# Extra Pool work and a scratch tile in the neighbour-gather loop of the attention stage

A Trainium2 kernel in raw Bass, reviewed for correctness before it was run.

## The reference

~~~python
import numpy as np
import jax
import jax.numpy as jnp
def _softmax(x, axis=-1):
    return jax.nn.softmax(x, axis=axis)
def _gelu(x):
    return jax.nn.gelu(x, approximate=True)
def _silu(x):
    return jax.nn.silu(x)
def _sigmoid(x):
    return jax.nn.sigmoid(x)
def _layernorm(x, axis=-1, eps=1e-05):
    m = jnp.mean(x, axis=axis, keepdims=True)
    v = jnp.var(x, axis=axis, keepdims=True)
    return (x - m) / jnp.sqrt(v + eps)
def _scatter_add(tgt, idx, src, axis=0):
    return tgt.at[idx].add(src)
def _segment_sum(src, seg, n):
    return jax.ops.segment_sum(src, seg, n)
kernel_name = 'mk_gnn_ffn_d2_gnn_r8_84a425'
def setup_inputs(seed: int=0):
    np.random.seed(seed)
    _w = jnp.asarray
    def _rec_inputs():
        import jax
        import jax.numpy as jnp
        _gk = jax.random.key(seed)
        x = -0.0002117 + 1 * jax.random.normal(jax.random.fold_in(_gk, 1), (12500, 256), jnp.float32)
        src = jax.random.randint(jax.random.fold_in(_gk, 2), (200000,), 0, 12500, jnp.int32)
        dst = jax.random.randint(jax.random.fold_in(_gk, 3), (200000,), 0, 12500, jnp.int32)
        _o = jnp.argsort(dst, stable=True)
        src = src[_o]
        dst = dst[_o]
        edge_weight = jax.random.uniform(jax.random.fold_in(_gk, 13), (200000,), jnp.float32, 0.0, 1)
        return (x, src, dst, edge_weight)
    x, src, dst, edge_weight = _rec_inputs()
    def _L0_gnn_setup():
        import jax, jax.numpy as jnp
        import numpy as np
        N_NODES = 12500
        N_EDGES = 400000
        IN_FEATS = 256
        OUT_FEATS = 256
        key = jax.random.key(seed)
        k1, k2, k3, k4, k5, k6 = jax.random.split(key, 6)
        features = jax.random.normal(k1, (N_NODES, IN_FEATS), dtype=jnp.float32)
        edge_src = jax.random.randint(k2, (N_EDGES,), 0, N_NODES, dtype=jnp.int64)
        edge_dst = jnp.sort(jax.random.randint(k3, (N_EDGES,), 0, N_NODES, dtype=jnp.int64))
        edge_weight = jax.random.uniform(k4, (N_EDGES,), dtype=jnp.float32)
        bound = 1.0 / np.sqrt(IN_FEATS)
        W = jax.random.uniform(k5, (OUT_FEATS, IN_FEATS), dtype=jnp.float32, minval=-bound, maxval=bound)
        b = jax.random.uniform(k6, (OUT_FEATS,), dtype=jnp.float32, minval=-bound, maxval=bound)
        return {'features': features, 'edge_src': edge_src, 'edge_dst': edge_dst, 'edge_weight': edge_weight, 'W': W, 'b': b}
    _L0_gnn_all = _L0_gnn_setup()
    _L0_gnn_in = {k: v for k, v in _L0_gnn_all.items() if k in ('W', 'b')}
    del _L0_gnn_all
    def _L0_ffn_setup():
        import math
        import jax, jax.numpy as jnp
        import numpy as np
        CAPACITY_FACTOR = 1.25
        key = jax.random.key(seed)
        ks = jax.random.split(key, 5)
        B, L, D, F, E = (8, 1024, 256, 1024, 8)
        h = jax.random.normal(ks[0], (B, L, D), dtype=jnp.float32)
        gate_w = jax.random.normal(ks[1], (D, E), dtype=jnp.float32) * 0.02
        gate_b = jnp.zeros((E,), dtype=jnp.float32)
        w1 = jax.random.normal(ks[2], (E, D, F), dtype=jnp.float32) * (1.0 / math.sqrt(D))
        b1 = jnp.zeros((E, F), dtype=jnp.float32)
        w2 = jax.random.normal(ks[3], (E, F, D), dtype=jnp.float32) * (1.0 / math.sqrt(F))
        b2 = jnp.zeros((E, D), dtype=jnp.float32)
        return {'h': h, 'gate_w': gate_w, 'gate_b': gate_b, 'w1': w1, 'b1': b1, 'w2': w2, 'b2': b2}
    _L0_ffn_all = _L0_ffn_setup()
    _L0_ffn_in = {k: v for k, v in _L0_ffn_all.items() if k in ('gate_w', 'gate_b', 'w1', 'b1', 'w2', 'b2')}
    del _L0_ffn_all
    def _L1_gnn_setup():
        import jax, jax.numpy as jnp
        import numpy as np
        N = 12500
        NNZ = 400000
        IN_DIM = 256
        OUT_DIM = 256
        BN_EPS = 1e-05
        key = jax.random.key(seed)
        ks = jax.random.split(key, 6)
        x = jax.random.normal(ks[0], (N, IN_DIM), dtype=jnp.float32)
        A_indices = jax.random.randint(ks[1], (2, NNZ), 0, N, dtype=jnp.int64)
        A_values = jax.random.uniform(ks[2], (NNZ,), dtype=jnp.float32)
        W = jax.random.normal(ks[3], (IN_DIM, OUT_DIM), dtype=jnp.float32) / np.sqrt(IN_DIM)
        bias = jax.random.normal(ks[4], (OUT_DIM,), dtype=jnp.float32) * 0.02
        gamma = jnp.ones((OUT_DIM,), dtype=jnp.float32)
        beta = jnp.zeros((OUT_DIM,), dtype=jnp.float32)
        return {'x': x, 'A_indices': A_indices, 'A_values': A_values, 'A_shape': N, 'W': W, 'bias': bias, 'gamma': gamma, 'beta': beta}
    _L1_gnn_all = _L1_gnn_setup()
    _L1_gnn_in = {k: v for k, v in _L1_gnn_all.items() if k in ('W', 'bias', 'gamma', 'beta')}
    del _L1_gnn_all
    def _L1_ffn_setup():
        import jax, jax.numpy as jnp
        import numpy as np
        B, N, D = (16, 512, 256)
        NUM_EXPERTS, TOP_K, HEADS = (4, 2, 4)
        N_EDGES = 131072
        LN_EPS = 1e-05
        def _layernorm(x, g, b):
            mu = x.mean(-1, keepdims=True)
            var = ((x - mu) ** 2).mean(-1, keepdims=True)
            return (x - mu) * jax.lax.rsqrt(var + LN_EPS) * g + b
        def _forward(x, edge_index, W_gat, att_src, att_dst, b_gat, ln_gamma, ln_beta, W1, b1, W2, b2):
            Bc, Nc, Dc = x.shape
            M = Bc * Nc
            x_flat = x.reshape(M, Dc)
            h = (x_flat @ W_gat).reshape(M, HEADS, NUM_EXPERTS)
            loops = jnp.arange(M, dtype=edge_index.dtype)
            src = jnp.concatenate([edge_index[0], loops])
            dst = jnp.concatenate([edge_index[1], loops])
            a_src = (h * att_src).sum(-1)
            a_dst = (h * att_dst).sum(-1)
            e = jax.nn.leaky_relu(a_src[src] + a_dst[dst], negative_slope=0.2)
            e_max = jax.ops.segment_max(e, dst, num_segments=M)
            ee = jnp.exp(e - e_max[dst])
            denom = jax.ops.segment_sum(ee, dst, num_segments=M)
            alpha = ee / (denom[dst] + 1e-16)
            msg = h[src] * alpha[:, :, None]
            agg = jax.ops.segment_sum(msg, dst, num_segments=M).reshape(M, HEADS * NUM_EXPERTS) + b_gat
            scores = _layernorm(agg, ln_gamma, ln_beta).reshape(M, HEADS, NUM_EXPERTS).mean(1)
            scores = scores.reshape(Bc, Nc, NUM_EXPERTS)
            topk_s, topk_i = jax.lax.top_k(scores, TOP_K)
            w = jax.nn.softmax(topk_s, axis=-1)
            out = jnp.zeros_like(x)
            for ei in range(NUM_EXPERTS):
                g = jnp.where(topk_i == ei, w, 0.0).sum(-1)
                hh = jax.nn.gelu(x @ W1[ei] + b1[ei], approximate=False)
                out = out + g[..., None] * (hh @ W2[ei] + b2[ei])
            return out
        key = jax.random.key(seed)
        ks = jax.random.split(key, 8)
        s = 0.05
        return {'x': jax.random.normal(ks[0], (B, N, D), jnp.float32), 'W_gat': jax.random.normal(ks[1], (D, HEADS * NUM_EXPERTS), jnp.float32) * s, 'att_src': jax.random.normal(ks[2], (HEADS, NUM_EXPERTS), jnp.float32) * s, 'att_dst': jax.random.normal(ks[3], (HEADS, NUM_EXPERTS), jnp.float32) * s, 'b_gat': jnp.zeros((HEADS * NUM_EXPERTS,), jnp.float32), 'ln_gamma': jnp.ones((HEADS * NUM_EXPERTS,), jnp.float32), 'ln_beta': jnp.zeros((HEADS * NUM_EXPERTS,), jnp.float32), 'W1': jax.random.normal(ks[4], (NUM_EXPERTS, D, 2 * D), jnp.float32) * s, 'b1': jnp.zeros((NUM_EXPERTS, 2 * D), jnp.float32), 'W2': jax.random.normal(ks[5], (NUM_EXPERTS, 2 * D, D), jnp.float32) * s, 'b2': jnp.zeros((NUM_EXPERTS, D), jnp.float32), 'edge_index': jax.random.randint(ks[6], (2, N_EDGES), 0, B * N, jnp.int32)}
    _L1_ffn_all = _L1_ffn_setup()
    _L1_ffn_in = {k: v for k, v in _L1_ffn_all.items() if k in ('W_gat', 'att_src', 'att_dst', 'b_gat', 'ln_gamma', 'ln_beta', 'W1', 'b1', 'W2', 'b2', 'edge_index')}
    del _L1_ffn_all
    return {'x': x, 'src': src, 'dst': dst, 'edge_weight': edge_weight, 'L0_gnn_W': _L0_gnn_in['W'], 'L0_gnn_b': _L0_gnn_in['b'], 'L0_ffn_gate_w': _L0_ffn_in['gate_w'], 'L0_ffn_gate_b': _L0_ffn_in['gate_b'], 'L0_ffn_w1': _L0_ffn_in['w1'], 'L0_ffn_b1': _L0_ffn_in['b1'], 'L0_ffn_w2': _L0_ffn_in['w2'], 'L0_ffn_b2': _L0_ffn_in['b2'], 'L1_gnn_W': _L1_gnn_in['W'], 'L1_gnn_bias': _L1_gnn_in['bias'], 'L1_gnn_gamma': _L1_gnn_in['gamma'], 'L1_gnn_beta': _L1_gnn_in['beta'], 'L1_ffn_W_gat': _L1_ffn_in['W_gat'], 'L1_ffn_att_src': _L1_ffn_in['att_src'], 'L1_ffn_att_dst': _L1_ffn_in['att_dst'], 'L1_ffn_b_gat': _L1_ffn_in['b_gat'], 'L1_ffn_ln_gamma': _L1_ffn_in['ln_gamma'], 'L1_ffn_ln_beta': _L1_ffn_in['ln_beta'], 'L1_ffn_W1': _L1_ffn_in['W1'], 'L1_ffn_b1': _L1_ffn_in['b1'], 'L1_ffn_W2': _L1_ffn_in['W2'], 'L1_ffn_b2': _L1_ffn_in['b2'], 'L1_ffn_edge_index': _L1_ffn_in['edge_index']}
def reference(x, src, dst, edge_weight, L0_gnn_W, L0_gnn_b, L0_ffn_gate_w, L0_ffn_gate_b, L0_ffn_w1, L0_ffn_b1, L0_ffn_w2, L0_ffn_b2, L1_gnn_W, L1_gnn_bias, L1_gnn_gamma, L1_gnn_beta, L1_ffn_W_gat, L1_ffn_att_src, L1_ffn_att_dst, L1_ffn_b_gat, L1_ffn_ln_gamma, L1_ffn_ln_beta, L1_ffn_W1, L1_ffn_b1, L1_ffn_W2, L1_ffn_b2, L1_ffn_edge_index):
    import jax
    import jax.numpy as jnp
    def _L0_gnn_ref(features, edge_src, edge_dst, edge_weight, W, b):
        import jax, jax.numpy as jnp
        import numpy as np
        N_NODES = 12500
        N_EDGES = 400000
        IN_FEATS = 256
        OUT_FEATS = 256
        msgs = features[edge_src] * edge_weight[:, None]
        agg = jax.ops.segment_sum(msgs, edge_dst, num_segments=N_NODES, indices_are_sorted=True)
        return jnp.einsum('ni,oi->no', agg, W) + b
    def _L0_ffn_ref(h, gate_w, gate_b, w1, b1, w2, b2):
        import math
        import jax, jax.numpy as jnp
        import numpy as np
        CAPACITY_FACTOR = 1.25
        B, L, D = h.shape
        E = gate_w.shape[1]
        T = B * L
        C = max(1, math.ceil(CAPACITY_FACTOR * T / E))
        x = h.reshape(T, D)
        logits = x @ gate_w + gate_b
        probs = jax.nn.softmax(logits, axis=-1)
        idx = jnp.argmax(probs, axis=-1)
        prb = jnp.take_along_axis(probs, idx[:, None], axis=1)[:, 0]
        one_hot = jax.nn.one_hot(idx, E, dtype=jnp.float32)
        pos = (jnp.cumsum(one_hot, axis=0) * one_hot).sum(-1).astype(jnp.int32) - 1
        kept = pos < C
        pos_safe = jnp.where(kept, pos, C)
        buf = jnp.zeros((E, C, D), dtype=h.dtype).at[idx, pos_safe].set(x, mode='drop')
        hmid = jax.nn.relu(jnp.einsum('ecd,edf->ecf', buf, w1) + b1[:, None, :])
        ybuf = jnp.einsum('ecf,efd->ecd', hmid, w2) + b2[:, None, :]
        pos_g = jnp.minimum(pos, C - 1)
        y_tok = ybuf[idx, pos_g] * (prb * kept)[:, None]
        y = y_tok.reshape(B, L, D)
        y = jnp.nan_to_num(y, nan=0.0, posinf=10000.0, neginf=-10000.0)
        return y
    def _L1_gnn_ref(x, A_indices, A_values, A_shape, W, bias, gamma, beta):
        import jax, jax.numpy as jnp
        import numpy as np
        N = 12500
        NNZ = 400000
        IN_DIM = 256
        OUT_DIM = 256
        BN_EPS = 1e-05
        h = jnp.einsum('nd,df->nf', x, W)
        row, col = (A_indices[0], A_indices[1])
        gathered = A_values[:, None] * h[col]
        agg = jax.ops.segment_sum(gathered, row, num_segments=A_shape)
        h = agg + bias
        mean = jnp.mean(h, axis=0)
        var = jnp.mean(jnp.square(h - mean), axis=0)
        h = (h - mean) * jax.lax.rsqrt(var + BN_EPS) * gamma + beta
        return jax.nn.relu(h)
    def _L1_ffn_ref(x, W_gat, att_src, att_dst, b_gat, ln_gamma, ln_beta, W1, b1, W2, b2, edge_index):
        import jax, jax.numpy as jnp
        import numpy as np
        B, N, D = (16, 512, 256)
        NUM_EXPERTS, TOP_K, HEADS = (4, 2, 4)
        N_EDGES = 131072
        LN_EPS = 1e-05
        def _layernorm(x, g, b):
            mu = x.mean(-1, keepdims=True)
            var = ((x - mu) ** 2).mean(-1, keepdims=True)
            return (x - mu) * jax.lax.rsqrt(var + LN_EPS) * g + b
        def _forward(x, edge_index, W_gat, att_src, att_dst, b_gat, ln_gamma, ln_beta, W1, b1, W2, b2):
            Bc, Nc, Dc = x.shape
            M = Bc * Nc
            x_flat = x.reshape(M, Dc)
            h = (x_flat @ W_gat).reshape(M, HEADS, NUM_EXPERTS)
            loops = jnp.arange(M, dtype=edge_index.dtype)
            src = jnp.concatenate([edge_index[0], loops])
            dst = jnp.concatenate([edge_index[1], loops])
            a_src = (h * att_src).sum(-1)
            a_dst = (h * att_dst).sum(-1)
            e = jax.nn.leaky_relu(a_src[src] + a_dst[dst], negative_slope=0.2)
            e_max = jax.ops.segment_max(e, dst, num_segments=M)
            ee = jnp.exp(e - e_max[dst])
            denom = jax.ops.segment_sum(ee, dst, num_segments=M)
            alpha = ee / (denom[dst] + 1e-16)
            msg = h[src] * alpha[:, :, None]
            agg = jax.ops.segment_sum(msg, dst, num_segments=M).reshape(M, HEADS * NUM_EXPERTS) + b_gat
            scores = _layernorm(agg, ln_gamma, ln_beta).reshape(M, HEADS, NUM_EXPERTS).mean(1)
            scores = scores.reshape(Bc, Nc, NUM_EXPERTS)
            topk_s, topk_i = jax.lax.top_k(scores, TOP_K)
            w = jax.nn.softmax(topk_s, axis=-1)
            out = jnp.zeros_like(x)
            for ei in range(NUM_EXPERTS):
                g = jnp.where(topk_i == ei, w, 0.0).sum(-1)
                hh = jax.nn.gelu(x @ W1[ei] + b1[ei], approximate=False)
                out = out + g[..., None] * (hh @ W2[ei] + b2[ei])
            return out
        return _forward(x, edge_index, W_gat, att_src, att_dst, b_gat, ln_gamma, ln_beta, W1, b1, W2, b2)
    edge_index = jnp.stack([src, dst])
    x = x + _L0_gnn_ref(_layernorm(x, axis=-1), src, dst, edge_weight, L0_gnn_W, L0_gnn_b)
    x = x + _L0_ffn_ref(_layernorm(x, axis=-1)[None], L0_ffn_gate_w, L0_ffn_gate_b, L0_ffn_w1, L0_ffn_b1, L0_ffn_w2, L0_ffn_b2)[0]
    x = x + _L1_gnn_ref(_layernorm(x, axis=-1), edge_index, edge_weight, 12500, L1_gnn_W, L1_gnn_bias, L1_gnn_gamma, L1_gnn_beta)
    x = x + _L1_ffn_ref(_layernorm(x, axis=-1)[None], L1_ffn_W_gat, L1_ffn_att_src, L1_ffn_att_dst, L1_ffn_b_gat, L1_ffn_ln_gamma, L1_ffn_ln_beta, L1_ffn_W1, L1_ffn_b1, L1_ffn_W2, L1_ffn_b2, L1_ffn_edge_index)[0]
    return x
_drawn_inputs = setup_inputs
def setup_inputs(seed=0):
    import zlib
    import numpy as np
    out = dict(_drawn_inputs(seed))
    spreads = {'L0_ffn_gate_b': (0.0, 0.1),
     'L0_ffn_b1': (0.0, 0.508),
     'L0_ffn_b2': (0.0, 0.421),
     'L1_gnn_gamma': (1.0, 0.2),
     'L1_gnn_beta': (0.0, 0.1),
     'L1_ffn_b_gat': (0.0, 0.1),
     'L1_ffn_ln_gamma': (1.0, 0.2),
     'L1_ffn_ln_beta': (0.0, 0.1),
     'L1_ffn_b1': (0.0, 0.1),
     'L1_ffn_b2': (0.0, 0.1)}
    factors = {'L1_gnn_bias': 64.0, 'L1_ffn_att_dst': 9.001}
    for name, (base, spread) in spreads.items():
        noise = np.random.default_rng([zlib.crc32(name.encode()), seed]).standard_normal(out[name].shape)
        drawn = base * np.exp(spread * noise) if base else spread * noise
        out[name] = jnp.asarray(drawn.astype(out[name].dtype))
    for name, factor in factors.items():
        out[name] = (out[name] * factor).astype(out[name].dtype)
    return out
~~~

## The kernel before

This version passed the check below.

Parts that the change does not touch are left out, as marked.

~~~python
import concourse.bass as bass
from concourse import mybir
from contextlib import ExitStack
from collections import namedtuple
F32, I32, BF16, U16 = mybir.dt.float32, mybir.dt.int32, mybir.dt.bfloat16, mybir.dt.uint16
ALU, ACT, AX = mybir.AluOpType, mybir.ActivationFunctionType, mybir.AxisListType
P = 128
N, D = 12500, 256
TILES = -(-N // P)
NPAD = TILES * P
BUCKETS = TILES + 1
GROUP = 7
GROUPS = TILES // GROUP
QUAD = 4
QUADS = -(-TILES // QUAD)
KEEP = 10 * GROUP
EDGES, GEDGES = 200000, 131072
LANES = 16
HALF = LANES // 2
BANKS, RING = 8, 4
FILLED = -(-EDGES // P)
ECH = -(-FILLED // LANES) * LANES
GCH = GEDGES // P
GREC = GCH + TILES
GBLOCKS = 33
GWIDE = GREC // GBLOCKS
EROWS = -(-ECH // P) * P
EPAIRS = -(-(-(-EDGES // P) + TILES) // LANES) * LANES
EBLK = -(-EPAIRS // P)
EXPERTS, CAP, HID = 8, -(-5 * N // (4 * 8)), 1024
SLOTS = 2048
GEXP, GHID, HEADS = 4, 512, 4
LN_EPS = BN_EPS = 1e-5
CTL = {n: i * EBLK * P for i, n in enumerate(("tile", "slot", "upto", "through"))}
CGROUPS = ECH // BANKS
# ... lines 36 to 40 left out
class Stage:
    def __init__(self, nc):
        self.nc, self.ctx, self.sems = nc, ExitStack(), []
    def sb(self, name, shape, dt):
        return self.ctx.enter_context(self.nc.sbuf_tensor(f"{name}_{self.nc.next_id()}", shape, dt))
    def ps(self, name, shape, dt=F32):
        return self.ctx.enter_context(self.nc.psum_tensor(f"{name}_{self.nc.next_id()}", shape, dt))
    def sem(self, name):
        s = self.nc.alloc_semaphore(f"{name}_{self.nc.next_id()}")
# ... lines 50 to 74 left out
def load_tiles(nc, eng, q, first, regs):
    for four in range(0, len(regs), 4):
        eng.reg_load(regs[four:four + 4], q.tile[0:1, bass.ds(first + four, 4)])
    return [nc.s_assert_within(eng.snap(r), 0, BUCKETS - 1, skip_runtime_bounds_check_because="a tile counts buckets begun before a pair, of which the first is left out")
            for r in regs]
def bc(ap, n, axis=2):
# ... lines 81 to 84 left out
def constants(nc, k):
    with Stage(nc) as s, nc.Block() as block:
        done = s.sem("constants_done")
        @block.gpsimd
        def _(pool):
            n = [0]
            def link(ins):
                n[0] += 1
                ins.then_inc(done, 1)
                pool.wait_ge(done, n[0])
            link(nc.gpsimd.iota(k.iota_i[:, :], pattern=[[1, P]], base=0, channel_multiplier=0))
            link(nc.gpsimd.tensor_copy(k.iota[:, :], k.iota_i[:, :]))
            link(nc.gpsimd.memset(k.ones[:, :], 1.0))
            link(nc.gpsimd.memset(k.ident[:, :], 0.0))
            link(nc.gpsimd.affine_select(out=k.ident[:, :], in_=k.ident[:, :], compare_op=ALU.not_equal, fill=1.0,
                                         base=0, pattern=[[-1, P]], channel_multiplier=1))
            link(nc.gpsimd.affine_select(out=k.before[:, :], in_=k.ones[:, :], compare_op=ALU.is_gt, fill=0.0,
                                         base=0, pattern=[[1, P]], channel_multiplier=-1))
            link(nc.gpsimd.iota(k.qcol_i[:, :], pattern=[[P, EBLK]], base=0, channel_multiplier=1))
            link(nc.gpsimd.tensor_copy(k.qcol[:, :], k.qcol_i[:, :]))
            link(nc.gpsimd.tensor_copy(k.ident_bf[:, :], k.ident[:, :]))
            link(nc.gpsimd.memset(k.eps[:, :], LN_EPS))
            nc.gpsimd.memset(k.zero[:, :], 0.0).then_inc(done, 1)
class Planner:
    def __init__(self, s, parts, per, sums=None, hit=None):
        B = BUCKETS
# ... lines 111 to 167 left out
E_FREE, G_FREE = 11, 10
KEY_BIAS, FIELD = 3 << 28, (1 << 14) - 1
OWN_BIAS, EDGE = 1 << 29, 1 << 14
# ... lines 171 to 396 left out
def pair_arrays(nc, k, plan, q, sources, negated, sorter, a):
    with Stage(nc) as s:
# ... lines 399 to 404 left out
        with nc.Block() as block:
            @block.gpsimd
            def _(pool):
                pair_gathers(nc, pool, w)
                nc.gpsimd.iota(own, pattern=[[-1, m]], base=m * P - 1, channel_multiplier=-m).then_inc(filled, 1)
            @block.sync
            def _(sp):
# ... lines 412 to 433 left out
def layer_norm_in(nc, k, a, sums, table, plan, e, q, sources, small, first_row, first_w):
# ... lines 435 to 439 left out
    with Stage(nc) as s:
        R = 6
# ... lines 442 to 449 left out
        LEAD, SUMS_AT, PAIRS_AT = 4, 4, 7
# ... lines 451 to 464 left out
        with nc.Block() as block:
# ... lines 466 to 497 left out
            def _(dve):
# ... lines 499 to 539 left out
                link(nc.vector.memset(e.pay[:, ECH:e.n], 0.0))
            @block.gpsimd
            def _(pool):
                pool.wait_ge(t.planned, 1)
                pair_gathers(nc, pool, w)
                pool.wait_ge(row_in, 16)
                for g in range(GROUPS):
                    pool.wait_ge(normed, (g + 1) * GROUP)
                    nc.gpsimd.tensor_tensor(agg[:, rows(g), :], agg[:, rows(g), :], bc(k.b0[:, :], GROUP, 1), ALU.add).then_inc(offset, 1)
            @block.tensor
            def _(pe):
# ... lines 551 to 617 left out
class Tally:
    COLS = 6
    STEPS = -(-GCH // COLS)
    FIRST = 8
# ... lines 622 to 675 left out
def aggregate_edges(nc, k, table, q, agg, begun, w, first, last, clear, words=None, bias=None, last_i=None):
# ... lines 677 to 679 left out
    SPAN = RING * BANKS
    share = lambda g: first + (last - first) * min(g, groups - 2) // (groups - 2)
    WIDE = D + 1 if begun else D
    with Stage(nc) as s:
# ... lines 684 to 686 left out
        NB = BANKS if last_i is None else BANKS - 1
        c = None if last_i is None else Tally(s, last_i)
        bias_p, centre = (None, None) if begun else (c.bench[:, GCH + n * 2 * D:GCH + (n + 1) * 2 * D].bitcast(F32) for n in range(2))
        part = s.ps("part", [P, NB, 512])
        worded = s.sem("worded")
# ... lines 692 to 696 left out
        with nc.Block() as block:
            @block.sync
            def _(sp):
                if c is not None:
                    tally_load(sp, c, gdst, 0)
                if not begun:
                    sp.dma_start(bias_p[:, :], bias.unsqueeze(0).to_broadcast([P, D])).then_inc(bias_in, 16)
                pieces = []
# ... lines 705 to 730 left out
                if n:
                    for h in range(2):
                        sp.wait_ge(cleared[h], len(range(h, n, 2)) * 16)
            @block.gpsimd
            def _(pool):
                for i in range(FILLED):
# ... lines 737 to 742 left out
            def _(dve):
                regs = [dve.alloc_register(f"tile{n}_{nc.next_id()}") for n in range(4)]
                def add(g):
                    for u in range(BANKS):
# ... lines 747 to 753 left out
                        nc.vector.tensor_tensor(sum_t, sum_t, part[:, p % NB, 0:WIDE], ALU.add).then_inc(added, 1)
                if begun:
                    nc.vector.memset(rows[:, :, D:WIDE], 1.0).then_inc(ready, 1)
                else:
# ... lines 758 to 780 left out
            def _(pe):
                if not begun:
                    nc.tensor.matmul(part[:, 0, 0:D], k.ones[0:1, :], k.mean[:, :], start=True, stop=True).then_inc(shown, 1)
                pe.wait_ge(ready, 1)
# ... lines 785 to 830 left out
def route_first(nc, k, sums, x1, dest, send, fetch, scale):
    rows = lambda v: v[0:NPAD, :].rearrange("(g j p) d -> g p j d", j=GROUP, p=P)
    xv, T, E, G = rows(x1), TILES, EXPERTS, GROUPS
    B = 5
    agg = sums[:, :, 0:D]
    with Stage(nc) as s:
# ... lines 837 to 840 left out
        LEAD = 4
# ... lines 842 to 856 left out
        with nc.Block() as block:
            @block.sync
            def _(sp):
                for g in range(G):
                    sp.dma_start(xv[g, :, :, :], agg[:, of(g), :]).then_inc(x_stored, 16)
                sp.wait_ge(x_stored, G * 16)
            @block.gpsimd
            def _(pool):
                for g in range(G):
# ... lines 866 to 1011 left out
FLT_MAX = 3.4028234663852886e38
def update_experts(nc, k, table, fetch, scale, x_old, x_new, h, small):
    rows = lambda v: v[0:NPAD, :].rearrange("(g j p) d -> g p j d", j=GROUP, p=P)
    xo, xn, hv = rows(x_old), rows(x_new), rows(h)
    B, YB = 3, 4
    with Stage(nc) as s:
# ... lines 1018 to 1036 left out
        with nc.Block() as block:
            @block.sync
            def _(sp):
# ... lines 1040 to 1061 left out
                for b in range(2):
                    sp.wait_ge(stored[b], GROUPS // 2 * 16)
            @block.gpsimd
            def _(pool):
                for g in range(GROUPS):
# ... lines 1067 to 1072 left out
                    if g >= 2:
                        pool.wait_ge(summed, g - 1)
                    nc.gpsimd.memset(clean[g % 2][:, :, :], 0.0).then_inc(cleared, 1)
            @block.vector
            def _(dve):
# ... lines 1078 to 1191 left out
FILL = 0.9
def run_experts(nc, k, xbuf, w1, b1, w2, b2, ybuf, w, first, plan, dest):
    W, FC, BLOCKS = 512, HID // P, SLOTS // 512
    slots_of = lambda g: min(W, CAP - g % BLOCKS * W)
    HB = 3
    xv = xbuf.rearrange("(g c p) d -> g p c d", p=P, c=4)
    yv = ybuf.rearrange("(g c p) d -> g p c d", p=P, c=4)
    NB = EXPERTS * BLOCKS
    last = len(w.steps)
    with Stage(nc) as s:
# ... lines 1202 to 1220 left out
        with nc.Block() as block:
# ... lines 1222 to 1320 left out
            def _(dve):
# ... lines 1322 to 1338 left out
                records_on_vector(nc, dve, k, w, r)
            @block.gpsimd
            def _(pool):
                sort_holds(pool, nc.gpsimd.tensor_copy, w, first, last)
def normalize_nodes(nc, k, sums, params, x_old, x_left, f_turned, w, width, result):
    rows = lambda v: v[0:NPAD, :].rearrange("(g j p) d -> g p j d", j=GROUP, p=P)
# ... lines 1345 to 1348 left out
    B, BY_ACT = 3, 8
    with Stage(nc) as s:
# ... lines 1351 to 1375 left out
        with nc.Block() as block:
            @block.sync
            def _(sp):
# ... lines 1379 to 1398 left out
                for b in range(2):
                    sp.wait_ge(f_stored[b], len(range(b, QUADS, 2)) * 16)
            @block.gpsimd
            def _(pool):
                nc.gpsimd.affine_select(out=last[:, :], in_=k.ones[:, :], compare_op=ALU.is_gt, fill=0.0,
                                        base=N - (TILES - 1) * P, pattern=[[0, P]], channel_multiplier=-1).then_inc(masked, 1)
                pool.wait_ge(params_in, 32)
                pool.wait_ge(weighed, 1)
                for g in range(GROUPS):
                    if g >= 2:
                        pool.wait_ge(summed, g - 1)
                    nc.gpsimd.tensor_tensor(part[g % 2][:, :, :], group(g), bc(gain[:, :], GROUP, 1), ALU.mult).then_inc(scaled, 1)
                    pool.wait_ge(scaled, g + 1)
                    nc.gpsimd.tensor_tensor(part[g % 2][:, :, :], part[g % 2][:, :, :], bc(beta_p[:, :], GROUP, 1), ALU.add).then_inc(parted, 1)
            @block.tensor
            def _(pe):
# ... lines 1415 to 1456 left out
            def _(act):
                for g in range(BY_ACT):
                    if g >= 2:
                        act.wait_ge(used, g - 1)
                    nc.scalar.activation(square[g % 2][:, :, :], group(g), ACT.Square).then_inc(squared, 1)
                act.wait_ge(all_squared, 1)
                nc.scalar.activation(std[:, :], var[:, :], ACT.Sqrt, bias=k.eps[:, :]).then_inc(rooted, 1)
                def root(g):
                    act.wait_ge(var_done, g + 1)
                    nc.scalar.activation(row_std[:, g % 2, :], mv[:, g % 2, :, 1], ACT.Sqrt, bias=k.eps[:, :]).then_inc(std_done, 1)
                def turn(t):
                    act.wait_ge(turned, t + 1)
                    if t >= 2 * QUAD and t % QUAD == 0:
                        act.wait_ge(multiplied, t // QUAD - 1)
                        act.wait_ge(f_stored[t // QUAD % 2], t // QUAD // 2 * 16)
                    nc.scalar.activation(xt[t // QUAD % 2][:, :, quad(t)], xt_ps[t % 2][:, :, :], ACT.Copy).then_inc(copied, 1)
                def widen(q):
                    act.wait_ge(multiplied, q + 1)
                    if q >= 2:
                        act.wait_ge(backed, q - 1)
                    nc.scalar.activation(wide[q % 2][:, 0:held(q) * P], wide_ps[q % 2][:, 0:held(q) * P], ACT.Copy).then_inc(widened, 1)
                def take(q):
                    act.wait_ge(backed, q + 1)
                    nc.scalar.activation(result[:, q * QUAD:q * QUAD + held(q), :].rearrange("p t w -> p (t w)"), out_ps[q % 2][:, 0:held(q) * width], ACT.Copy).then_inc(made, 1)
                def norm(t):
                    g, j = t // GROUP, t % GROUP
                    if j == 0:
                        act.wait_ge(inverted, g + 1)
                        if g >= 2:
                            act.wait_ge(turned, (g - 1) * GROUP)
                    nc.scalar.activation(f[g % 2][:, j, :], sums[:, t, :], ACT.Identity, bias=away[:, g % 2, j:j + 1],
                                         scale=rstd[:, g % 2, j:j + 1]).then_inc(normed, 1)
                root(0)
                for t in range(LEAD):
                    norm(t)
                root(1)
                turn(0)
                for t in range(TILES):
                    g, j = t // GROUP, t % GROUP
                    if t < TILES - 1:
                        turn(t + 1)
                    if j == 1 and 2 <= g + 1 < GROUPS:
                        root(g + 1)
                    if t + LEAD < TILES:
                        norm(t + LEAD)
                    if t >= QUAD and t % QUAD == 0:
                        widen(t // QUAD - 1)
                    if t >= QUAD and t % QUAD == 2:
                        take(t // QUAD - 1)
                widen(QUADS - 1)
                for q in range((TILES - 3) // QUAD, QUADS):
                    take(q)
            @block.vector
            def _(dve):
                link = Chain(dve, chain)
                own = part[0]
                for g in range(BY_ACT, GROUPS):
                    link(nc.vector.tensor_tensor((partial if g == BY_ACT else own)[:, :, :], group(g), group(g), ALU.mult))
                    n = GROUP - 1 if g == GROUPS - 1 else GROUP
                    if g > BY_ACT:
                        link(nc.vector.tensor_tensor(partial[:, 0:n, :], partial[:, 0:n, :], own[:, 0:n, :], ALU.add))
                dve.sem_inc(gathered, 1)
                dve.wait_ge(params_in, 32)
                dve.wait_ge(used, BY_ACT + 1)
                link(nc.vector.tensor_scalar(var[:, :], sq_ps[:, 0:D], 1.0 / N, None, ALU.mult))
                dve.sem_inc(all_squared, 1)
                dve.wait_ge(rooted, 1)
                link(nc.vector.reciprocal(std[:, :], std[:, :]))
                link(nc.vector.tensor_tensor(gain[:, :], std[:, :], gamma_p[:, :], ALU.mult))
                dve.sem_inc(weighed, 1)
                def add(g):
                    dve.wait_ge(parted, g + 1)
                    dve.wait_ge(loaded[g % B], (g // B + 1) * 16)
                    link(nc.vector.scalar_tensor_tensor(group(g), part[g % 2][:, :, :], 0.0, x[g % B][:, :, :], ALU.max, ALU.add))
                    dve.sem_inc(summed, 1)
                def moments(g):
                    for j in range(GROUP):
                        link(nc.vector.bn_stats(stats[:, j, :], sums[:, g * GROUP + j, :]))
                        link(nc.vector.bn_aggr(mv[:, g % 2, j, :], stats[:, j, :]))
                    dve.sem_inc(var_done, 1)
                add(0)
                moments(0)
                for g in range(GROUPS):
                    if g < GROUPS - 1:
                        add(g + 1)
                    dve.wait_ge(std_done, g + 1)
                    if g >= 2:
                        dve.wait_ge(normed, (g - 1) * GROUP)
                    link(nc.vector.reciprocal(rstd[:, g % 2, :], row_std[:, g % 2, :]))
                    link(nc.vector.reciprocal(rstd_ps, row_std[:, g % 2, :]))
                    link(nc.vector.scalar_tensor_tensor(away[:, g % 2, :], mv[:, g % 2, :, 0], -1.0, rstd_ps, ALU.mult, ALU.mult))
                    dve.sem_inc(inverted, 1)
                    if g < GROUPS - 1:
                        moments(g + 1)
GROWS = HEADS * GEXP + 2 * HEADS
def attend(nc, k, a, heads, table, sorted_words, res, f_turned, ys, spare):
    W, S, B = HEADS * GEXP, HEADS * GEXP + HEADS, GWIDE
    FAR = -1e30
    FC, HB = GHID // P, 4
    STEPS, HALVES, PIECES = -(-TILES // QUAD) * GEXP, TILES // 2 * GEXP, 4
    pairs_of = lambda n: range(2 * (n // GEXP), min(2 * (n // GEXP) + 2, TILES // 2))
    half_at = lambda n: 2 * n if n <= STEPS - GEXP else 2 * (STEPS - GEXP) + n - (STEPS - GEXP)
    halves = [(n, k2, h) for n in range(STEPS) for h, k2 in enumerate(pairs_of(n))]
    assert len(halves) == HALVES and all(halves[half_at(n)][0] == n for n in range(STEPS))
    wide = lambda n: 2 * P * len(pairs_of(n))
    due = lambda b: HALVES * (b + 1) // GBLOCKS + 1
    yv = ys.rearrange("(k q p) (e d) -> k e p q d", q=2, p=P, e=GEXP)
    with Stage(nc) as s:
        y_all = s.sb("y_all", [P, 3, 2, D], F32)
        y = [y_all[:, n, :, :] for n in range(3)]
        hid = [s.sb(f"hid{n}", [P, FC, QUAD * P], F32) for n in range(2)]
        mine, src, dst = s.sb("mine", [P, TILES, GROWS], F32), s.sb("src", [P, GREC], I32), s.sb("dst", [P, 1], I32)
        words = hid[0][:, :, :].rearrange("p c t -> p (c t)")[:, 0:GREC].bitcast(I32)
        prod = hid[1][:, :, :].rearrange("p c t -> p (c t)")[:, 0:TILES * W].rearrange("p (t w) -> p t w", w=W)
        flag = hid[1][:, :, :].rearrange("p c t -> p (c t)")[:, 0:GREC].bitcast(I32)
        led = y_all[:, :, :, :].rearrange("p n q d -> p (n q d)")[:, 0:GREC]
        start = s.sb("start", [P, GREC], F32)
        cont, far = s.sb("cont", [P, GBLOCKS, B + 1], F32), s.sb("far", [P, B + 1], F32)
        first, none, has, fix, away, spot = (s.sb(n, [P, 1], F32) for n in ("first", "none", "has", "fix", "away", "spot"))
        fix_i, spot_i = s.sb("fix_i", [P, 1], I32), s.sb("spot_i", [P, 1], I32)
        begun = s.sb("begun", [P, GROWS], F32)
        rows = [s.sb(f"rows{n}", [P, B, GROWS], F32) for n in range(3)]
        out = [s.sb(f"out{n}", [P, B + 1, GROWS], F32) for n in range(2)]
        theirs, score = s.sb("theirs", [P, HEADS, B + 1], F32), s.sb("score", [P, HEADS, B + 1], F32)
        goal = [s.sb(f"goal{n}", [P, HEADS, B + 1], F32) for n in range(2)]
        top = [s.sb(f"top{n}", [P, HEADS, B + 1], F32) for n in range(2)]
        power = s.sb("power", [P, 2, HEADS, B + 1], F32)
        tail, tails = s.sb("tail", [P, 3, S], F32), s.sb("tails", [S, 3, P + 1], F32)
        best, step = s.sb("best", [S, P + 1], F32), s.sb("step", [S, 2, P + 1], F32)
        joined, open_p = s.sb("joined", [S, P + 1], F32), s.sb("open_p", [S, P + 1], F32)
        row, both, fixed = s.sb("row", [P, GROWS], F32), s.sb("both", [P, 3, S], F32), s.sb("fixed", [P, GROWS], F32)
        small_ps = s.ps("small_ps", [P, 512])
        tail_ps, carry_ps = small_ps[0:S, P:4 * P].rearrange("s (n p) -> s n p", n=3), small_ps[:, 0:2 * S].rearrange("p (n s) -> p n s", n=2)
        w1, w2 = s.sb("w1", [P, GEXP, 2, GHID], F32), spare[:, 0:16 * D].rearrange("p (e c d) -> p e c d", e=GEXP, c=FC)
        ft = [spare[:, (16 + 4 * n) * D:(20 + 4 * n) * D].rearrange("p (c t) -> p c t", c=2) for n in range(2)]
        value = spare[:, 26 * D:26 * D + W * (B + 1)].rearrange("p (w j) -> p w j", w=W)
        b1, b2 = s.sb("b1", [P, GEXP, FC], F32), s.sb("b2", [P, GEXP, D], F32)
        hid_ps = [s.ps(f"hid_ps{n}", [P, QUAD * P]) for n in range(HB)]
        y_ps = [s.ps(f"y_ps{n}", [P, 2, D]) for n in range(2)]
        weights = [s.sem(f"weights{e}") for e in range(GEXP)]
        words_in, tabled, indexed, table_in = (s.sem(n) for n in ("words_in", "tabled", "indexed", "table_in"))
        begun_at, hid_mult, hid_done, y_mult, y_taken = (s.sem(n) for n in (
            "begun_at", "hid_mult", "hid_done", "y_mult", "y_taken"))
        ft_in, y_out = [s.sem(f"ft_in{h}") for h in range(2)], [s.sem(f"y_out{h}") for h in range(3)]
        gathered = [s.sem(f"gathered{n}") for n in range(3)]
        stored = [s.sem(f"stored{n}") for n in range(2)]
        spared = s.sem("spared")
        own, chain, freed, shifted, exped, made, tail_done, tail_turned, tail_exp, tail_exped, joined_done, carried, row_in, row_exp, row_exped, row_done, row_out = (
            s.sem(n) for n in ("own", "chain", "freed", "shifted", "exped", "made", "tail_done", "tail_turned", "tail_exp",
                               "tail_exped", "joined_done", "carried", "row_in", "row_exp", "row_exped", "row_done", "row_out"))
        by_row = res[0:P * GREC, :].rearrange("(p c) w -> p c w", p=P)
        at = lambda index: bass.IndirectOffsetOnAxis(ap=index, axis=0)
        with nc.Block() as block:
            @block.gpsimd
            def _(pool):
                pool.wait_ge(indexed, 1)
                pool.wait_ge(table_in, 16)
                pool.indirect_dma_start(out=begun[:, :], out_offset=None, in_=table, in_offset=at(dst[:, 0:1])).then_inc(own, 16)
                for b in range(GBLOCKS):
                    if b >= 3:
                        pool.wait_ge(freed, b - 2)
                    for j in range(B):
                        pool.indirect_dma_start(out=rows[b % 3][:, j, :], out_offset=None, in_=table,
                                                in_offset=at(src[:, b * B + j:b * B + j + 1])).then_inc(gathered[b % 3], 16)
                for n in range(2):
                    pool.wait_ge(stored[n], len(range(n, GBLOCKS, 2)) * 16)
                pool.indirect_dma_start(out=row[:, :], out_offset=None, in_=res, in_offset=at(fix_i[:, 0:1])).then_inc(row_in, 16)
                pool.wait_ge(row_done, 1)
                pool.wait_ge(spared, 16)
                pool.indirect_dma_start(out=res, out_offset=at(spot_i[:, 0:1]), in_=fixed[:, :], in_offset=None).then_inc(row_out, 16)
                pool.wait_ge(row_out, 16)
            @block.sync
            def _(sp):
                def load(q):
                    cols_q = wide(GEXP * q)
                    if q >= 2:
                        sp.wait_ge(hid_mult, FC * GEXP * (q - 1))
                    sp.dma_start(ft[q % 2][:, :, 0:cols_q], f_turned[q, :, :, 0:cols_q]).then_inc(ft_in[q % 2], 16)
                def store_block(b):
                    sp.wait_ge(made, b + 1)
                    sp.dma_start(by_row[:, b * B:(b + 1) * B, :], out[b % 2][:, 1:B + 1, :]).then_inc(stored[b % 2], 16)
                sp.dma_start(words, sorted_words[0:P * GREC].rearrange("(p n) -> p n", p=P)).then_inc(words_in, 16)
                load(0)
                for e in range(GEXP):
                    if e == 2:
                        sp.wait_ge(tabled, 1)
                        sp.dma_start(table.rearrange("(t p) w -> p t w", p=P), mine[:, :, :]).then_inc(table_in, 16)
                    sp.dma_start(w1[:, e, :, :], a["L1_ffn_W1"][e, :, :].rearrange("(c p) f -> p c f", p=P)).then_inc(weights[e], 16)
                    sp.dma_start(w2[:, e, :, :], a["L1_ffn_W2"][e, :, :].rearrange("(c p) d -> p c d", p=P)).then_inc(weights[e], 16)
                    sp.dma_start(b1[:, e, :], a["L1_ffn_b1"][e, :].rearrange("(c p) -> p c", p=P), allow_slow_non_contiguous=True).then_inc(weights[e], 16)
                    sp.dma_start(b2[:, e, :], a["L1_ffn_b2"][e:e + 1, :].to_broadcast([P, D])).then_inc(weights[e], 16)
                load(1)
                sp.dma_start(res[P * GREC:P * GREC + P, :], k.zero[:, 0:GROWS]).then_inc(spared, 16)
                for m, (n, k2, h) in enumerate(halves):
                    if h == 0 and n % GEXP == 0 and 2 <= n // GEXP + 1 < QUADS:
                        load(n // GEXP + 1)
                    for b in range(GBLOCKS):
                        if due(b) + PIECES - 1 == m:
                            store_block(b)
                    sp.wait_ge(y_taken, m + 1)
                    sp.dma_start(yv[k2, n % GEXP, :, :, :], y[m % 3]).then_inc(y_out[m % 3], 16)
                for b in range(GBLOCKS):
                    if due(b) + PIECES - 1 >= HALVES:
                        store_block(b)
                for n in range(2):
                    sp.wait_ge(stored[n], len(range(n, GBLOCKS, 2)) * 16)
                sp.wait_ge(spared, 16)
                for n in range(3):
                    sp.wait_ge(y_out[n], len(range(n, HALVES, 3)) * 16)
            @block.tensor
            def _(pe):
                def hidden(n):
                    e, cols_n = n % GEXP, wide(n)
                    if n < GEXP:
                        pe.wait_ge(weights[e], 64)
                    pe.wait_ge(ft_in[n // GEXP % 2], (n // GEXP // 2 + 1) * 16)
                    for fc in range(FC):
                        m = FC * n + fc
                        if m >= HB:
                            pe.wait_ge(hid_done, m - HB + 1)
                        for d in range(2):
                            ins = nc.tensor.matmul(hid_ps[m % HB][:, 0:cols_n], w1[:, e, d, fc * P:(fc + 1) * P], ft[n // GEXP % 2][:, d, 0:cols_n], start=d == 0, stop=d == 1)
                        ins.then_inc(hid_mult, 1)
                def results(m, n, h):
                    if m >= 2:
                        pe.wait_ge(y_taken, m - 1)
                    for q in range(2):
                        at = (2 * h + q) * P
                        for fc in range(FC):
                            if h == 0 and q == 0:
                                pe.wait_ge(hid_done, FC * n + fc + 1)
                            ins = nc.tensor.matmul(y_ps[m % 2][:, q, :], hid[n % 2][:, fc, at:at + P], w2[:, n % GEXP, fc, :], start=fc == 0, stop=fc == FC - 1)
                    ins.then_inc(y_mult, 1)
                hidden(0)
                for m, (n, k2, h) in enumerate(halves):
                    if h == 0:
                        if n + 1 < STEPS:
                            hidden(n + 1)
                    results(m, n, h)
                pe.wait_ge(tail_done, 1)
                for n in range(3):
                    ins = nc.tensor.transpose(tail_ps[:, n, :], tail[:, n, :], k.ident[:, :])
                ins.then_inc(tail_turned, 1)
                pe.wait_ge(joined_done, 1)
                for n, v in enumerate((best, joined)):
                    ins = nc.tensor.transpose(carry_ps[:, n, :], v[:, 0:P], k.ident[0:S, 0:S])
                ins.then_inc(carried, 1)
            @block.scalar
            def _(act):
                def powers(b):
                    act.wait_ge(shifted, b + 1)
                    nc.scalar.activation(power[:, :, :, 1:B + 1], power[:, :, :, 1:B + 1], ACT.Exp).then_inc(exped, 1)
                act.wait_ge(begun_at, 1)
                for n in range(STEPS):
                    if n < GEXP:
                        act.wait_ge(weights[n], 64)
                    if n >= 2:
                        act.wait_ge(y_mult, half_at(n - 1))
                    for fc in range(FC):
                        m = FC * n + fc
                        act.wait_ge(hid_mult, m + 1)
                        nc.scalar.activation(hid[n % 2][:, fc, 0:wide(n)], hid_ps[m % HB][:, 0:wide(n)], ACT.Gelu, bias=b1[:, n % GEXP, fc:fc + 1]).then_inc(hid_done, 1)
                    for b in range(GBLOCKS):
                        if n and half_at(n - 1) <= due(b) + 1 < half_at(n):
                            powers(b)
                for b in range(GBLOCKS):
                    if due(b) + 1 >= half_at(STEPS - 1):
                        powers(b)
                act.wait_ge(tail_exp, 1)
                nc.scalar.activation(step[:, :, 1:P + 1], step[:, :, 1:P + 1], ACT.Exp).then_inc(tail_exped, 1)
                act.wait_ge(row_exp, 1)
                nc.scalar.activation(both[:, 1:3, :], both[:, 1:3, :], ACT.Exp).then_inc(row_exped, 1)
            @block.vector
            def _(dve):
                link = Chain(dve, chain)
                v = nc.vector
                inner = lambda t: t[:, :, 1:B + 1]
                link(v.tensor_copy(mine[:, :, 0:W], heads[:, :, :]))
                for n in range(2):
                    link(v.tensor_tensor(prod, heads[:, :, :], bc(k.att[:, n, :], TILES, 1), ALU.mult))
                    link(v.tensor_reduce(mine[:, :, W + n * HEADS:W + (n + 1) * HEADS], prod.rearrange("p t (h e) -> p t h e", h=HEADS), AX.X, ALU.add))
                dve.sem_inc(tabled, 1)
                dve.wait_ge(words_in, 16)
                link(v.tensor_scalar(src[:, :], words, FIELD, None, ALU.bitwise_and))
                link(v.tensor_scalar(dst[:, :], words[:, 0:1], 15, FIELD, ALU.logical_shift_right, ALU.bitwise_and))
# ... lines 1742 to 1762 left out
                dve.wait_ge(own, 16)
                link(v.tensor_copy(theirs[:, :, 0], begun[:, S:GROWS]))
                def records(b):
                    h = b % 2
                    at_b = slice(b * B, (b + 1) * B)
                    cells = rows[b % 3][:, :, :].rearrange("p j c -> p c j")
                    dve.wait_ge(gathered[b % 3], (b // 3 + 1) * B * 16)
                    link(v.tensor_tensor(inner(theirs), cells[:, S:GROWS, :], bc(start[:, at_b], HEADS, 1), ALU.mult))
                    if b:
                        link(v.tensor_copy(theirs[:, :, 0], goal[1 - h][:, :, B]))
# ... lines 1773 to 1797 left out
                    link(*(v.tensor_tensor_scan(sums[:, W + n, :], keep[:, n, :], weight[:, n, :], 0.0, ALU.mult, ALU.add) for n in range(HEADS)))
                    link(v.tensor_copy(sums[:, S:GROWS, 1:B + 1], inner(top[h])))
                    dve.sem_inc(made, 1)
                    yield
# ... lines 1802 to 1822 left out
                widen = lambda dest, src4: (v.tensor_copy(dest[:, 0:W].rearrange("p (h e) -> p h e", h=HEADS), bc(src4, GEXP)), v.tensor_copy(dest[:, W:S], src4))
                link(*widen(tail[:, 0, :], end[:, S:GROWS]))
                link(v.tensor_copy(tail[:, 1, :], end[:, 0:S]))
                link(v.tensor_copy(tail[:, 2, :], has[:, 0:1].to_broadcast([P, S])))
# ... lines 1827 to 1844 left out
                dve.wait_ge(row_in, 16)
                link(*widen(both[:, 0, :], row[:, S:GROWS]))
                dve.wait_ge(carried, 1)
                link(v.tensor_copy(both[:, 2, :], carry_ps[:, 0, :]))
# ... lines 1849 to 1854 left out
                link(v.tensor_tensor(both[:, 2, :], both[:, 2, :], carry_ps[:, 1, :], ALU.mult))
                link(v.tensor_copy(fixed[:, S:GROWS], row[:, S:GROWS]))
                link(v.tensor_tensor(fixed[:, 0:S], both[:, 1, :], both[:, 2, :], ALU.add))
                dve.sem_inc(row_done, 1)
def mix_experts(nc, k, a, res, last_i, x, x_left, ys, result):
    W, T, E, M = HEADS * GEXP, TILES, GEXP, 2 * GROUP
    S, SUMMED = W + HEADS, 2
    turns = [(0, GROUP)] + [(at, M) for at in range(GROUP, T - GROUP, M)] + [(T - GROUP, GROUP)]
    TURNS = len(turns)
    turn_of = [m for m, (_, size) in enumerate(turns) for _ in range(size)]
    YB, R = 7, 4
    xl, outv = (v.rearrange("(g j p) d -> g p j d", j=GROUP, p=P) for v in (x_left, result))
    yv = ys.rearrange("(k q p) w -> k p q w", q=2, p=P)
    with Stage(nc) as s:
        nodes = s.sb("nodes", [P, T, GROWS], F32)
        v, sq = s.sb("v", [P, M, W], F32), s.sb("sq", [P, M, W], F32)
        rec = s.sb("rec", [P, M, HEADS], F32)
# ... lines 1872 to 1883 left out
        with nc.Block() as block:
            @block.gpsimd
            def _(pool):
                for t in range(T):
# ... lines 1888 to 2029 left out
def program(nc, a, out, scratch):
    with ExitStack() as ctx:
        k = Kept()
        def const(name, shape, dt):
            return ctx.enter_context(nc.sbuf_tensor(name, shape, dt))
# ... lines 2035 to 2085 left out
        W = HEADS * GEXP
# ... lines 2087 to 2096 left out
        with Stage(nc):
            with Stage(nc) as s:
# ... lines 2099 to 2107 left out
                with Stage(nc):
                    ys = scratch("expert_rows", [NPAD, GEXP * D], F32)
                    table, res = scratch("gat", [NPAD, GROWS], F32), scratch("attended", [(GREC + 1) * P, GROWS], F32)
                    spare = agg[:, KEEP:BUCKETS, :].rearrange("p t d -> p (t d)")
                    attend(nc, k, a, heads, table, words_g, res, f3t, ys, spare)
                    mix_experts(nc, k, a, res, last_i, agg, x3, ys, out)
def kernel(**inputs):
# ... lines 2115 to 2134 left out
    a = {n: nc.dram_tensor(f"in_{n}", v.shape, mybir.dt.from_np(v.dtype), kind="ExternalInput").ap() for n, v in arrays.items()}
    out = nc.dram_tensor("out_x", (NPAD, D), F32, kind="ExternalOutput").ap()
    def scratch(name, shape, dt):
        return nc.dram_tensor(name, shape, dt, kind="Internal").ap()
# ... lines 2139 to 2142 left out
~~~

## The change

The attention stage gathers one table row per partition and record, with 33 blocks of 34 indirect DMAs issued back to back from the Pool queue. The change puts a short Pool instruction after each gather, a memset of a private 128 by 128 scratch tile called `rest`. Descriptor generation is then spaced out instead of running as one burst. Nothing reads the scratch tile, so the computed result is meant to stay the same.

~~~diff
--- before.py
+++ after.py
@@ -1573,9 +1573,9 @@
         start = s.sb("start", [P, GREC], F32)
         cont, far = s.sb("cont", [P, GBLOCKS, B + 1], F32), s.sb("far", [P, B + 1], F32)
         first, none, has, fix, away, spot = (s.sb(n, [P, 1], F32) for n in ("first", "none", "has", "fix", "away", "spot"))
         fix_i, spot_i = s.sb("fix_i", [P, 1], I32), s.sb("spot_i", [P, 1], I32)
-        begun = s.sb("begun", [P, GROWS], F32)
+        begun, rest = s.sb("begun", [P, GROWS], F32), s.sb("rest", [P, P], F32)
         rows = [s.sb(f"rows{n}", [P, B, GROWS], F32) for n in range(3)]
         out = [s.sb(f"out{n}", [P, B + 1, GROWS], F32) for n in range(2)]
         theirs, score = s.sb("theirs", [P, HEADS, B + 1], F32), s.sb("score", [P, HEADS, B + 1], F32)
         goal = [s.sb(f"goal{n}", [P, HEADS, B + 1], F32) for n in range(2)]
@@ -1617,8 +1617,9 @@
                         pool.wait_ge(freed, b - 2)
                     for j in range(B):
                         pool.indirect_dma_start(out=rows[b % 3][:, j, :], out_offset=None, in_=table,
                                                 in_offset=at(src[:, b * B + j:b * B + j + 1])).then_inc(gathered[b % 3], 16)
+                        nc.gpsimd.memset(rest[:, :], 0.0)
                 for n in range(2):
                     pool.wait_ge(stored[n], len(range(n, GBLOCKS, 2)) * 16)
                 pool.indirect_dma_start(out=row[:, :], out_offset=None, in_=res, in_offset=at(fix_i[:, 0:1])).then_inc(row_in, 16)
                 pool.wait_ge(row_done, 1)
~~~

## The check

The check is the build for the chip, then a run in the instruction-level simulator with its race detector on. The run must end, and the outputs must be finite and agree with the reference within bounds. The ways it can end:

A. it passes
B. a data race: two accesses to the same memory (SBUF, PSUM or DRAM) that nothing orders, a PSUM bank conflict among them
C. a semaphore race: a wait that different increments can meet, or an increment or clear that is not ordered with a wait and can change what the wait sees
D. deadlock or hang: instructions wait on each other for ever, whether the build finds the cycle, the simulator stops, or the run times out
E. NaN or inf turns up in an output or on the way
F. wrong values: finite, but they differ from the reference by more than the check allows
G. a read of memory that was never written or still holds another tile's data, or an access out of bounds
H. the build refuses the kernel: no space, an operand or instruction that the hardware rules do not allow, or a check of the builder such as low-precision accumulation
I. the chip stops the program with an error

## The review, before the run

**Scope.** Two lines change. One allocates `rest` as `[P, P]` F32. The other issues `nc.gpsimd.memset(rest[:, :], 0.0)` inside `for j in range(B)`.

**`rest`, the new buffer (highest risk).**
- The only writer is Pool, and there is no reader.
- GREC = 1024 + 98 = 1122, so GBLOCKS = 33 and B = 34. The same 512 bytes on all 128 partitions are therefore written 33 * 34 = 1122 times.
- The memset carries no `then_inc`, and no wait names an earlier memset.
- For b = 0, j = 0 and j = 1, the stream is gather, memset, gather, memset with no wait between. The two memsets overlap fully, and only issue order separates them.
- For b >= 3, `pool.wait_ge(freed, b - 2)` waits on the Vector engine's progress through gathered rows. The `gathered` increments belong to the DMAs, so no memset completion enters that chain.
- The Trainium skill's "GPSIMD Engine Reference" says completion gates only what waits on the instruction's semaphore. It does not hold back the next Pool instruction, and the cores may be in different instructions.
- On silicon, core k rewrites its own 16 partitions with the same zero, so the value is harmless. A race detector that needs a semaphore between conflicting accesses sees write after write with no edge.
- The rest of the kernel respects such edges on one engine. `constants` links each Pool instruction but the last with `ins.then_inc(done, 1)` and `pool.wait_ge(done, n[0])`. `normalize_nodes` waits on `scaled` between two Pool writes of `part[g % 2]`. Most of the Vector code runs through `Chain`.
- No visible line shows two unsynchronised writes of one buffer by one non-PE engine passing. What remains open is whether the detector exempts write after write inside one engine's queue.

**Semaphore counts.** The memset increments nothing, so they do not move. `gathered[b % 3]` still gains B * 16 = 544 per block and is waited on at `(b // 3 + 1) * B * 16`. `freed`, `stored`, `row_in`, `row_done` and `row_out` are as before. A semaphore race is closed.

**Placement of `then_inc`.** It stays on the indirect DMA, before the new line. The memset does not steal it.

**Deadlock.** A memset waits for nothing, so the Pool queue only gets slower. The sync, PE, ACT and DVE orders do not change. 1122 short memsets cannot exhaust a run.

**Gather buffers.** `rows[b % 3]` is still protected by `freed`, and `rest` is a separate allocation with no view onto `hid`, `y_all` or `spare`. The gathers and the memset therefore share no bytes.

**Stage exit.** The bytes of `rest` are used again by `mix_experts`. `constants` also ends with a Pool memset that nothing in its block waits on, and that passes, so the end of the block orders it.

**Space.**
- `rest` costs 512 bytes per partition. The stage's other tensors sum to about 92 KB: `hid` 16,384, `w1` 16,384, `rows` 9,792, `mine` 9,408, `out` 6,720, `y_all` 6,144 and smaller ones.
- If `agg` is 99 * 256 * 4 = 101,376 and `heads` 6,272, the total is near 200 KB, against about 213 KB usable (208 KiB, the Trainium skill's "SBUF — State Buffer"). The kept constants come out of the remaining 13 KB.
- This probably fits. The declarations in `program` are not shown, so it is not proved.

**Operand rules and dtype.** A Pool memset of F32 into SBUF is already used elsewhere (`k.ones`, `clean`). No PSUM is involved.

**Values.** Nothing reads `rest`, so there is no uninitialised read, NaN or numeric change. Sharing the SBUF port with the Vector engine changes timing only.

**Least trusted place:** the repeated unsynchronised memset of one tile, from its second execution on.

A 0.29, B 0.57, C 0.01, D 0.02, E 0.005, F 0.01, G 0.01, H 0.08, I 0.005

Forecast: B

## The result

The version failed with a data race.

~~~text
RaceCondition: Single-core race (core 0)
WRITE(rest_129599) without proper synchronization with prior op WRITE(rest_129599) which is Pool instruction #3543, but this WRITE is only synchronized with Pool instructions through #3540.
Prior Instruction I-129683 :  PL Memset out=[dt.float32@rest_129599_set:[[128, 128], [1, 128]]] mode=Const constant=0 
Current Instruction I-129687 :  PL Memset out=[dt.float32@rest_129599_set:[[128, 128], [1, 128]]] mode=Const constant=0 
~~~

## The repair

A later version passed the same check. Against the failing version:

~~~diff
--- before.py
+++ after.py
@@ -1594,37 +1594,39 @@
         hid_ps = [s.ps(f"hid_ps{n}", [P, QUAD * P]) for n in range(HB)]
         y_ps = [s.ps(f"y_ps{n}", [P, 2, D]) for n in range(2)]
         weights = [s.sem(f"weights{e}") for e in range(GEXP)]
         words_in, tabled, indexed, table_in = (s.sem(n) for n in ("words_in", "tabled", "indexed", "table_in"))
         begun_at, hid_mult, hid_done, y_mult, y_taken = (s.sem(n) for n in (
             "begun_at", "hid_mult", "hid_done", "y_mult", "y_taken"))
         ft_in, y_out = [s.sem(f"ft_in{h}") for h in range(2)], [s.sem(f"y_out{h}") for h in range(3)]
         gathered = [s.sem(f"gathered{n}") for n in range(3)]
         stored = [s.sem(f"stored{n}") for n in range(2)]
-        spared = s.sem("spared")
+        spared, rested = s.sem("spared"), s.sem("rested")
         own, chain, freed, shifted, exped, made, tail_done, tail_turned, tail_exp, tail_exped, joined_done, carried, row_in, row_exp, row_exped, row_done, row_out = (
             s.sem(n) for n in ("own", "chain", "freed", "shifted", "exped", "made", "tail_done", "tail_turned", "tail_exp",
                                "tail_exped", "joined_done", "carried", "row_in", "row_exp", "row_exped", "row_done", "row_out"))
         by_row = res[0:P * GREC, :].rearrange("(p c) w -> p c w", p=P)
         at = lambda index: bass.IndirectOffsetOnAxis(ap=index, axis=0)
         with nc.Block() as block:
             @block.gpsimd
             def _(pool):
                 pool.wait_ge(indexed, 1)
                 pool.wait_ge(table_in, 16)
                 pool.indirect_dma_start(out=begun[:, :], out_offset=None, in_=table, in_offset=at(dst[:, 0:1])).then_inc(own, 16)
                 for b in range(GBLOCKS):
                     if b >= 3:
                         pool.wait_ge(freed, b - 2)
                     for j in range(B):
                         pool.indirect_dma_start(out=rows[b % 3][:, j, :], out_offset=None, in_=table,
                                                 in_offset=at(src[:, b * B + j:b * B + j + 1])).then_inc(gathered[b % 3], 16)
-                        nc.gpsimd.memset(rest[:, :], 0.0)
+                        if b or j:
+                            pool.wait_ge(rested, b * B + j)
+                        nc.gpsimd.memset(rest[:, :], 0.0).then_inc(rested, 1)
                 for n in range(2):
                     pool.wait_ge(stored[n], len(range(n, GBLOCKS, 2)) * 16)
                 pool.indirect_dma_start(out=row[:, :], out_offset=None, in_=res, in_offset=at(fix_i[:, 0:1])).then_inc(row_in, 16)
                 pool.wait_ge(row_done, 1)
                 pool.wait_ge(spared, 16)
                 pool.indirect_dma_start(out=res, out_offset=at(spot_i[:, 0:1]), in_=fixed[:, :], in_offset=None).then_inc(row_out, 16)
                 pool.wait_ge(row_out, 16)
             @block.sync
             def _(sp):
~~~

## Which parts matter

Each of these was run through the same check:

- only the part of the repair at lines 1603 to 1603 (from `spared = s.sem("spared")`) of the failing version: failed with a data race, as before

## Why

**The fault.** The added line `nc.gpsimd.memset(rest[:, :], 0.0)` stands inside `for j in range(B)`, inside `for b in range(GBLOCKS)`. With GBLOCKS = 33 and B = 34 it is issued 1122 times. Every execution writes the whole of one tile, `rest`, allocated once as `[P, P]`. It carries no `then_inc`, and no other Pool compute instruction stands in the loop, so no semaphore there records that a memset has finished, and no wait in the loop can be tied to one.

By the code, the first pair with nothing between them is b = 0, j = 0 and b = 0, j = 1. The Pool stream there is gather, memset, gather, memset. The gather increments `gathered[b % 3]`, which belongs to the DMA and which Pool never waits on. The later `pool.wait_ge(freed, b - 2)` comes only from b = 3 on; the lines that increment `freed` are left out, and no memset increments it.

**How the message arises.** Both instructions in the report are `PL Memset` with the same output, `rest_129599_set:[[128, 128], [1, 128]]`. The prior one is Pool instruction #3543. The current one is synchronised only with Pool instructions through #3540, so #3543 is not covered. Place in the Pool queue does not count as an order between the two writes. The checker wants some synchronisation beyond that place, although both run on one engine and store the same constant.

**What the repair does.** The increment `nc.gpsimd.memset(rest[:, :], 0.0).then_inc(rested, 1)` makes each completion visible. The wait `pool.wait_ge(rested, b * B + j)` stands before the next memset. At trip (b, j) exactly b * 34 + j memsets come earlier in the code, each worth 1. The wait therefore passes only when all of them are complete. The last trip waits for 1121, and the semaphore ends at 1122. Only these memsets increment `rested`, and the wait comes after their increments in the same queue, so it can always be met.

This gives each write a real order after the one before it, so the race is removed and not hidden. The gather lines are unchanged.

**Which lines matter.** The declaration `spared, rested = s.sem("spared"), s.sem("rested")` only makes the name available. Run alone, it failed with the same race. The cure therefore lies in the increment and the wait, which no run separates. An increment without the wait would leave the writes unordered, and a wait without the increment would never be met; both are not run. The guard `if b or j:` skips a wait for 0, which asks for nothing, so it should have no part in the ordering (not run).

**What the evidence does not settle.** The report does not name the loop trip of either memset. It does not say what synchronised the current write through #3540. No run shows whether waiting for the previous memset only, on another kind of edge, or giving `rest` several slots would also satisfy the checker. The repaired version has no wait on the final memset and passes, so that one needed nothing more for this check.

## On a chip

Very likely no harm in this kernel: every memset writes the same zero and no line reads `rest`, so the order of the writes cannot change a result. That rests on the code, and on the Trainium skill's "GPSIMD Engine Reference", by which each Pool core serves its own 16 partitions in every instruction. How the end of the block holds a later stage off these bytes is not printed. Nothing shown runs it on a chip.

## The review in hindsight

The review was right, in the letter and in the cause. The deciding step was "The memset carries no `then_inc`, and no wait names an earlier memset", followed by checking that neither `gathered` nor `freed` carries a memset's completion. Its use of `constants` and `normalize_nodes` as examples of same-engine links was sound evidence that Pool program order alone was not being relied on in those places.

It left one question open, whether the detector exempts write after write within one engine's queue. The report answers it for Pool: it does not. That doubt explains the 0.29 left on A.

One smaller step went further than the visible code. "The bytes of `rest` are used again by `mix_experts`" was stated as a fact, though no address is shown. It did not affect the forecast.

## What to carry to other kernels

When an instruction is added to a raw loop for its timing alone, check its output as carefully as a real result: a tile whose same bytes Pool writes on every trip needs, for this check, an edge from each write to the next, even though one engine makes them all and even if nothing reads it. An instruction with no `then_inc` gives later waits nothing of its own to hold on to, and the semaphore of a DMA issued from the same queue counts the DMA, not that instruction. When one semaphore counts the trips, make the wait equal the number of earlier increments, as `b * B + j` does here. Declaring the semaphore without the increment and the wait leaves the race in place.
